# A change to a kernel

A Trainium2 kernel in raw Bass. Each change is traced through the code before it is run; then its result is given, and at the end why.

## The inputs

The reference program's inputs, by name, type and shape:

~~~text
L0_attn_x: float32 [4, 1024, 256]
L0_attn_wq: float32 [256, 256]
L0_attn_wk: float32 [256, 256]
L0_attn_wv: float32 [256, 256]
L0_attn_wo: float32 [256, 256]
L0_ffn_router_w: float32 [256, 8]
L0_ffn_router_b: float32 [8]
L0_ffn_w1: float32 [8, 256, 1024]
L0_ffn_b1: float32 [8, 1024]
L0_ffn_w2: float32 [8, 1024, 256]
L0_ffn_b2: float32 [8, 256]
L0_c: float32 [4, 256]
L0_wmod: float32 [256, 1536]
~~~

## The kernel

This version passes the check below. Parts that the changes do not touch are left out, as marked.

~~~python
from contextlib import ExitStack
import concourse.bass as bass
from concourse import mybir
ALU = mybir.AluOpType
ACT = mybir.ActivationFunctionType
AX = mybir.AxisListType
F32 = mybir.dt.float32
BF16 = mybir.dt.bfloat16
I32 = mybir.dt.int32
U32 = mybir.dt.uint32
P = 128
B, T, D = 4, 1024, 256
N = B * T
NT = T // P
NTALL = N // P
KD = D // P
NH, HD = 16, 16
HG = 4
NG = NH // HG
# ... lines 20 to 27 left out
def build_kernel(nc, x, wq, wk, wv, wo, router_w, router_b, w1, b1, w2, b2, c, wmod, out):
    with ExitStack() as ctx:
        def sb(name, shape, dt=F32):
            return ctx.enter_context(nc.sbuf_tensor(name, shape, dt))
        def sem(name):
            return ctx.enter_context(nc.semaphore(name))
# ... lines 34 to 70 left out
        s_const, s_cload, s_mload, s_wload = sem("s_const"), sem("s_cload"), sem("s_mload"), [sem(f"s_wload{i}") for i in range(3)]
        s_ld, s_tab, s_mload2 = sem("s_ld"), sem("s_tab"), sem("s_mload2")
        x_v = x.rearrange("b (n p) d -> b p n d", p=P)
        out_v = out.rearrange("b (n p) d -> b p n d", p=P)
        h_v = h_table.rearrange("(b n p) d -> b p n d", b=B, p=P)
        fst = ExitStack()
        def sf(name, shape, dt=F32):
            return fst.enter_context(nc.sbuf_tensor(name, shape, dt))
        PB = 4
        st = sf("st", [P, NT, 6])
        mv = sf("mv", [P, NT, 2])
        var_e = sf("var_e", [P, NT])
        rstd = sf("rstd", [P, NT])
        st2 = sf("st2", [P, NT, 6])
        mv2 = sf("mv2", [P, NT, 2])
        var_e2 = sf("var_e2", [P, NT])
        rstd2 = sf("rstd2", [P, NT])
        y_mx = sf("y_mx", [P, 2, NT, 3 * NH])
        y_cnt = sf("y_cnt", [P, NT])
        y_ext = sf("y_ext", [P, 3])
# ... lines 91 to 100 stand in the diff
        qk = sf("qk", [P, NT, 2 * NH, HD])
        vv = sf("vv", [P, 2, NT, NH, HD + 1])
        k_st = sf("k_st", [P, 2, NT, HG, 2, HD])
        q_st = sf("q_st", [P, 2, NT, HG, 2, HD])
        o_tok = sf("o_tok", [P, NT, NH, HD])
        RUN = 256
        mx = sf("mx", [P, RUN])
        qm = sf("qm", [P, 2, RUN], BF16)
        k_far = sf("k_far", [P, T], BF16)
        k_max = sf("k_max", [P, 1])
        k_max1 = sf("k_max1", [P, 1])
        over = sf("over", [P, P], BF16)
        k_not = sf("k_not", [P, T], BF16)
        minus1 = sf("minus1", [P, 1], BF16)
        left = sf("left", [P, T], BF16)
        kd = sf("kd", [P, 2, T])
        ks = sf("ks", [P, 2, P])
        qx = sf("qx", [P, 2, T])
        uq = sf("uq", [P, T], BF16)
        q_has = sf("q_has", [P, P], BF16)
        z_rank = sf("z_rank", [P, P])
        wk_r = sf("wk_r", [P, P], BF16)
        kb = sf("kb", [P, P])
        k_one = sf("k_one", [P, HG, P])
        k_opp = sf("k_opp", [P, HG, P], BF16)
        lw = sf("lw", [P, HG, P], BF16)
        neg_in = sf("neg_in", [P, HG, P], BF16)
        p_buf = sf("p_buf", [P, PB, HG, 512])
        o_sb = sf("o_sb", [P, 512])
        o_inv = sf("o_inv", [P, 4, HG])
        n_lo = sf("n_lo", [P, 1])
        z_lo = sf("z_lo", [P, 4, HG])
        good = sf("good", [P, 5])
        c_t = sf("c_t", [P, KD, B])
        g_abs = sf("g_abs", [P, 2 * KD * B])
        carry = sf("carry", [P, 1])
# ... lines 137 to 145 stand in the diff
        logit = sf("logit", [P, NT, E])
        l_max = sf("l_max", [P, NT])
        lt = sf("lt", [P, 2 * P])
        onesz = sf("onesz", [P, HG, P], BF16)
        sgn = sf("sgn", [P, 1])
        identb = sf("identb", [P, P], BF16)
        take = sf("take", [P, P], BF16)
        upto = sf("upto", [P, P], BF16)
        tie = sf("tie", [P, P])
        thr_w = sf("thr_w", [P, P])
        back = sf("back", [P, P], BF16)
        part_r = sf("part_r", [P, P])
        partner = sf("partner", [P, P], BF16)
        kinds = sf("kinds", [P, P], BF16)
        TINY = 1e-30
# ... lines 161 to 168 stand in the diff
        f_kp, f_cnr, f_uq, f_wk, f_pv, f_O, f_osb = (sem(n) for n in (
            "f_kp", "f_cnr", "f_uq", "f_wk", "f_pv", "f_O", "f_osb"))
        f_otok, f_x2, f_woga, f_h2, f_hev, f_lm, f_lexp, f_lt = (sem(n) for n in (
            "f_otok", "f_x2", "f_woga", "f_h2", "f_hev", "f_lm", "f_lexp", "f_lt"))
        f_good, f_goods, f_flag, f_hout = (sem(n) for n in ("f_good", "f_goods", "f_flag", "f_hout"))
        f_outl = [sem("f_outl0"), sem("f_outl1")]
        f_csig, f_ct, f_mod01, f_mraw, f_mod = (sem(n) for n in ("f_csig", "f_ct", "f_mod01", "f_mraw", "f_mod"))
        f_x0 = [sem("f_x0_0"), sem("f_x0_1")]
        f_cexp, f_wt, f_n0 = sem("f_cexp"), sem("f_wt"), sem("f_n0")
        f_pr, f_out, f_var2, f_rstd2 = (sem(n) for n in ("f_pr", "f_out", "f_var2", "f_rstd2"))
        UNITS = (((1, 128, 384), (3, 384, 128)), ((0, 0, 512),), ((2, 256, 256), (6, 768, 256)), ((4, 512, 512),),
                 ((0, 512, 512),), ((1, 512, 512),), ((2, 512, 512),), ((3, 512, 512),), ((5, 640, 384), (7, 896, 128)))
        NU = len(UNITS)
        GA = B * NG
        FIRST = (1, 4)
        ring_at, m_at, pv_at = {}, {}, {}
        DIAG = (0, 1, 2, 3, 8)
        def tri_of(gi, u):
            return len(DIAG) * gi + DIAG.index(u) + 1
        def buf(u):
            q = ring_at[u] % 3
            return ps[:, 2 * q:2 * q + 2, :]
        def full_of(u):
            return f_full[ring_at[u] % 3], ring_at[u] // 3 + 1
        def free_of(u):
            return f_free[ring_at[u] % 3], ring_at[u] // 3 + 1
        def heads(g):
# ... lines 196 to 205 stand in the diff
        def norm_group(b):
            return 1 if b == LAST - 1 else 3
        def halves(b):
# ... lines 209 to 217 stand in the diff
            return 2 * n + 3 + (kind[0] == "Q")
        with nc.Block() as blk:
            @blk.tensor
            def _(pe):
                def begin(u):
                    i = ring_at[u] = len(ring_at)
                    if i >= 3:
                        pe.wait_ge(f_free[i % 3], i // 3)
                def m_begin(k):
                    i = m_at[k] = len(m_at)
                    if i:
                        pe.wait_ge(f_mfree, i)
                def m_drained(k):
                    pe.wait_ge(f_mfree, m_at[k] + 1)
                def turn_c():
                    m_begin(("C",))
                    pe.wait_ge(s_const, 1)
# ... lines 235 to 272 left out
                def turn_x(b, half):
                    u = ("T", b, half)
                    begin(u)
                    for t in range(4 * half, 4 * half + 4):
                        pe.wait_ge(f_xhat, NT * b + t + 1)
# ... lines 278 to 280 left out
                def project(b, t):
                    u = ("Y", b, t)
                    begin(u)
                    pe.wait_ge(f_hT, 2 * b + t // 4 + 1)
# ... lines 285 to 323 left out
                def scores(gi, u):
# ... lines 325 to 333 left out
                    for i, t0, w in UNITS[u]:
                        run = max(min(RUN - t0, w), 0)
                        last = (i, t0, w) == UNITS[u][-1]
                        for h in range(HG):
# ... lines 338 to 340 left out
                            m = pe.matmul(o, key, qx[r, par, t0:t0 + w], start=True, stop=not run)
                            if h % 2 and last and not run:
                                m.then_inc(full_of(("S", gi, u, h // 2))[0], 1)
                        for h in range(HG * (run > 0)):
                            r = slice(32 * h, 32 * h + 32)
                            o = buf(("S", gi, u, h // 2))[:, h % 2, lo:lo + run]
                            m = pe.matmul(o, over[r, :], qm[r, par, t0:t0 + run], start=False, stop=True)
# ... lines 348 to 363 left out
                def values(gi, u, i, c, lo, t0, w, first=False):
                    o = t0 - 512 * c
                    for h in range(HG):
                        m = pe.matmul(ps[32 * h:32 * h + HD + 1, 6, o:o + w], vv[:, (gi // NG) % 2, i, HG * (gi % NG) + h, :],
                                      p_of(gi, u)[:, h, lo:lo + w], start=first, stop=False, skip_group_check=True)
                    return m
                def pv(gi, u):
# ... lines 371 to 373 left out
                    else:
                        for a in range(2):
                            pe.wait_ge(*free_of(("Z", gi, c, a) if u in FIRST else ("S", gi, u, a)))
# ... lines 377 to 428 left out
                def project_o(b, half):
                    u = ("P", b, half)
                    begin(u)
                    pe.wait_ge(*free_of(("OT", b, half)))
# ... lines 433 to 446 left out
                def logits(b, hs):
                    m_begin(("L", b, hs))
                    for half in hs:
                        pe.wait_ge(*free_of(("HT", b, half)))
# ... lines 451 to 483 left out
                for gi in range(GA):
# ... lines 485 to 487 left out
                    tiles = pre and g in (1, 2)
                    t0 = 4 * (g - 1)
# ... lines 490 to 501 left out
                    if tiles:
                        project(b + 1, t0)
# ... lines 504 to 513 left out
                    if tiles:
                        project(b + 1, t0 + 1)
# ... lines 516 to 532 left out
                    if tiles:
                        project(b + 1, t0 + 2)
# ... lines 535 to 551 left out
                    if tiles:
                        project(b + 1, t0 + 3)
# ... lines 554 to 583 left out
            def _(sp):
# ... lines 585 to 609 left out
                sp.dma_start(rb_sb[:, :], router_b.rearrange("(o e) -> o e", o=1).to_broadcast([P, E])).then_inc(s_ld, 16)
# ... lines 611 to 637 left out
            def _(pool):
                def first_rstd(b, half):
                    ts = slice(4 * half, 4 * half + 4)
                    pool.wait_ge(f_var, 2 * b + half + 1)
                    pool.tensor_tensor(rstd[:, ts], var_e[:, ts], half_neg[:, ts], ALU.pow)
                    pool.drain().then_inc(f_rstd, 1)
# ... lines 644 to 648 left out
                def stage(n):
# ... lines 650 to 653 left out
                        pool.wait_ge(f_stage, 4)
                    for dst, lo in ((k_st, NH), (q_st, 0)):
                        for s in range(2):
                            m = pool.tensor_copy(dst[:, n % 2, :, :, s, :], qk[:, :, lo + HG * g:lo + HG * g + HG, :])
                        m.then_inc(f_stage, 1)
                def tri(gi, u):
                    for a in range(2):
                        pool.wait_ge(*free_of(("Z", gi, 0, a) if u == 1 else ("S", gi, u, a)))
                    lo = 0
                    for i, t0, w in UNITS[u]:
                        if t0 == P * i:
                            p = p_of(gi, u)[:, :, lo:lo + P]
                            m = pool.affine_select(p, p, [[0, HG], [1, P]], ALU.is_ge, 0.0, base=0, channel_multiplier=-1)
                        lo += w
                    m.then_inc(f_tri, 1)
                def keep(b, t):
                    pool.wait_ge(f_one, NT * b + t + 1)
# ... lines 671 to 679 stand in the diff
                pool.memset(rw_sb[:, :, :], 0.0)
                pool.drain()
                pool.affine_select(ident[:, :], ident[:, :], [[-1, P]], ALU.not_equal, 1.0, base=0,
                                   channel_multiplier=1)
                pool.drain().then_inc(s_const, 1)
                pool.memset(ones_f[:, :], 1.0)
                pool.iota(first_of[:, :], [[-1, HD]], base=HD, channel_multiplier=0,
                          allow_small_or_imprecise_dtypes=True)
                pool.iota(iota_lo[:, :], [[1, 32]], base=0, channel_multiplier=0,
                          allow_small_or_imprecise_dtypes=True)
                pool.iota(iota_hi[:, :], [[1, 16]], base=0, channel_multiplier=0,
                          allow_small_or_imprecise_dtypes=True)
                pool.iota(p_col[:, :], [[0, 1]], base=0, channel_multiplier=1,
                          allow_small_or_imprecise_dtypes=True)
                pool.iota(tile_no[:, :], [[P, NTALL]], base=0, channel_multiplier=0,
                          allow_small_or_imprecise_dtypes=True)
                pool.memset(over[:, :], -0.625)
# ... lines 697 to 704 left out
                pool.memset(vv[:, :, :, :, HD:HD + 1], 1.0)
# ... lines 706 to 715 left out
                    lo = 32 * h
                    pool.affine_select(part_r[:, lo + HD:lo + 32], part_r[:, lo + HD:lo + 32], [[-1, HD]],
                                       ALU.not_equal, 1.0, base=-lo, channel_multiplier=1)
                    pool.affine_select(part_r[:, lo:lo + HD], part_r[:, lo:lo + HD], [[-1, HD]],
                                       ALU.not_equal, 1.0, base=-lo - HD, channel_multiplier=1)
                pool.drain().then_inc(f_const, 1)
                first_rstd(0, 1)
                for t in range(NT):
                    keep(0, t)
                for k in range(15):
                    for m in range(3):
                        pool.memset(bit_u[:, k, m:m + 1], (m + 1) << (28 - 2 * k))
                    pool.memset(bit_f[:, k:k + 1], float(1 << (28 - 2 * k)))
                for gi in range(GA):
                    b, g = divmod(gi, NG)
                    pre, post = b + 1 < B, b > 0
                    tiles = pre and g in (1, 2)
# ... lines 733 to 744 stand in the diff
                    tri(gi, 3)
                    if g == 0 or g == 3 and pre:
                        stage(gi + 2)
                    if tiles:
                        keep(b + 1, t0 + 1)
                    if g == 1 and pre:
                        first_rstd(b + 1, 1)
                    if tiles:
                        keep(b + 1, t0 + 2)
                        keep(b + 1, t0 + 3)
                    if g == 2 and pre:
                        stage(gi + 2)
                    tri(gi, 8)
                    if g == 0:
                        stage(gi + 3)
                pool.wait_ge(s_const, 2)
# ... lines 761 to 765 left out
            def _(act):
                def take_w(i):
                    act.wait_ge(*full_of(("WT", i)))
                    for w in ((0, 1), (2,))[i]:
                        act.activation(w_t[:, :, w * D:(w + 1) * D],
                                       buf(("WT", i))[:, w % 2, :].rearrange("p (k d) -> p k d", k=KD), ACT.Copy).then_inc(f_wt, 1)
                    act.drain().then_inc(free_of(("WT", i))[0], 1)
                def take_mod_cols():
                    act.wait_ge(*full_of(("MT",)))
                    act.activation(mod_t[:, 2:6, :, :], buf(("MT",))[:, 0, 0:4 * KD * B].rearrange(
                        "p (j k b) -> p j k b", j=4, k=KD), ACT.Copy).then_inc(free_of(("MT",))[0], 1)
                def take_mod_rows():
                    act.wait_ge(*full_of(("MR",)))
                    act.activation(mod_rows[:, 0:2 * D], buf(("MR",))[0:B, 0, :], ACT.Copy)
                    act.activation(g_row, buf(("MR",))[0:B, 1, 0:D], ACT.Copy).then_inc(free_of(("MR",))[0], 1)
                    act.drain().then_inc(f_mraw, 1)
                def stage_half(half):
                    act.wait_ge(f_keep, 4 * half + 4)
                    ts = slice(4 * half, 4 * half + 4)
                    for dst, lo in ((k_st, NH), (q_st, 0)):
                        for s in range(2):
                            m = act.activation(dst[:, 0, ts, :, s, :], qk[:, ts, lo:lo + HG, :], ACT.Copy)
                        m.then_inc(f_stage, 1)
                def evict_y(b, t):
                    u = ("Y", b, t)
# ... lines 791 to 809 stand in the diff
                    if kind == "K0":
                        act.activation(ks[:, n % 2, :], ps[:, 7, 0:P], ACT.Identity, scale=sgn[:, :])
                    out_r = kd[:, n % 2, lo:lo + 512] if kind[0] == "K" else qx[:, n % 2, lo:lo + 512]
                    act.activation(out_r, ps[:, 7, :], ACT.Relu, scale=sgn[:, :]).then_inc(f_mfree, 1)
                def exps(gi, u):
                    j = NU * gi + u - PB
                    if j >= 0:
                        act.wait_ge(f_pv, pv_at[j // NU, j % NU])
                    for a in range(2):
                        w = ("S", gi, u, a)
                        act.wait_ge(*full_of(w))
                        act.activation(p_of(gi, u)[:, 2 * a:2 * a + 2, :], buf(w), ACT.Exp, scale=0.25).then_inc(free_of(w)[0], 1)
                def out_bank(gi, c):
                    i = 2 * gi + c
                    act.wait_ge(f_O, i + 1)
                    if i:
                        act.wait_ge(f_mfull, m_at["O", (i - 1) // 2, (i - 1) % 2] + 1)
                    act.activation(o_sb[:, :], ps[:, 6, :], ACT.Copy).then_inc(f_osb, 1)
                def evict_t(kind, b, half):
                    u = (kind, b, half)
                    act.wait_ge(*full_of(u))
                    act.activation(o_t[:, :, 512 * half:512 * half + 512], buf(u), ACT.Copy).then_inc(free_of(u)[0], 1)
                def take_logits(b, hs):
                    act.wait_ge(f_mfull, m_at["L", b, hs] + 1)
                    w = P * len(hs)
                    act.activation(lt[:, 0:w], ps[:, 7, 0:w], ACT.Copy).then_inc(f_mfree, 1)
                    act.drain().then_inc(f_lt, 1)
                def router_exp(b, hs):
                    ts = slice(4 * hs[0], 4 * hs[-1] + 4)
                    act.wait_ge(f_lm, b + 1 + (b == LAST) * hs[-1])
                    act.activation(logit[:, ts, :], logit[:, ts, :], ACT.Exp).then_inc(f_lexp, 1)
                act.wait_ge(s_cload, 16)
                act.activation(c_sig, c_sb, ACT.Exp, scale=-1.0)
                act.drain().then_inc(f_cexp, 1)
                take_w(0)
                take_w(1)
# ... lines 846 to 859 stand in the diff
                rows("Q1", 0)
                for gi in range(GA):
                    b, g = divmod(gi, NG)
                    n = gi + 1
                    more, pre, post = n < GA, b + 1 < B, b > 0
                    tiles = pre and g in (1, 2)
                    t0 = 4 * (g - 1)
                    exps(gi, 0)
                    exps(gi, 1)
                    if gi == 0:
                        take_mod_rows()
                    if more:
                        rows("K0", n)
                    if tiles:
                        evict_y(b + 1, t0)
                    if gi:
                        out_bank(gi - 1, 1)
                    exps(gi, 2)
                    if more:
# ... lines 879 to 885 stand in the diff
                    if more:
                        rows("Q0", n)
                    if g == 0 and post:
                        evict_t("OT", b - 1, 0)
                    exps(gi, 5)
                    if more:
                        rows("Q1", n)
# ... lines 893 to 899 stand in the diff
                    exps(gi, 6)
                    if post and g == norm_group(b - 1):
# ... lines 902 to 916 stand in the diff
                evict_t("OT", LAST, 1)
                evict_t("HT", LAST, 0)
                take_logits(LAST, (0,))
                evict_t("HT", LAST, 1)
                router_exp(LAST, (0,))
                take_logits(LAST, (1,))
                router_exp(LAST, (1,))
            @blk.vector
            def _(dve):
                def m_full(k):
                    dve.wait_ge(f_mfull, m_at[k] + 1)
                def constants():
                    dve.memset(ps[:, 6, :], 0.0).then_inc(f_n0, 1)
                    dve.memset(onesz[:, :, :], 0.0)
                    dve.memset(minus1[:, :], -1.0)
                    dve.drain()
# ... lines 933 to 935 left out
                    dve.tensor_reduce(sgn[:, :], ident[:, :].rearrange("p (h s d) -> p s h d", s=2, d=HD)[:, 0], AX.XY, ALU.add)
# ... lines 937 to 943 left out
                def router_constants():
                    dve.tensor_reduce(e_of_q[:, :], ident[:, :].rearrange("p (a e) -> p e a", e=E), AX.X, ALU.add)
                    dve.drain()
                    dve.tensor_copy(same_e[:, :].rearrange("p (a e) -> p a e", e=E),
                                    e_of_q[:, :].unsqueeze(1).to_broadcast([P, P // E, E]))
# ... lines 949 to 982 left out
                def first_half_keys():
# ... lines 984 to 987 left out
                    dve.tensor_tensor_scan(left[:, h], k_not[:, h], minus1[:, :].to_broadcast([P, 512]), TOPK + 0.5,
# ... lines 989 to 993 left out
                    dve.scalar_tensor_tensor(k_one[:, :, :], kd[:, 0, 0:P].unsqueeze(1).to_broadcast([P, HG, P]), 0.0,
                                             onesz[:, :, :], ALU.is_gt, ALU.mult)
                    dve.scalar_tensor_tensor(k_opp[:, :, :], ks[:, 0, :].unsqueeze(1).to_broadcast([P, HG, P]), 0.0,
# ... lines 997 to 1004 left out
                def second_half_keys():
# ... lines 1006 to 1010 left out
                    dve.tensor_tensor_scan(left[:, h], k_not[:, h], minus1[:, :].to_broadcast([P, 512]), carry[:, :],
                                           ALU.add, ALU.add)
                    dve.drain()
                    dve.tensor_reduce(k_max1[:, :], kd[:, 0, RUN:T], AX.X, ALU.max)
# ... lines 1015 to 1027 left out
                def norm_stats(b, half):
# ... lines 1029 to 1039 left out
                    dve.tensor_scalar(var_e[:, ts], mv[:, ts, 1], EPS, None, ALU.add).then_inc(f_var, 1)
                def normalize(b, half):
                    dve.wait_ge(f_rstd, 2 * b + half + 1)
                    for t in range(4 * half, 4 * half + 4):
                        dve.tensor_scalar(x_in[:, t % 4, :], x_in[:, t % 4, :] if b else xr[:, t, 0:D], mv[:, t, 0:1], rstd[:, t:t + 1],
                                          ALU.subtract, ALU.mult).then_inc(f_xhat, 1)
                def modulate(b, half):
                    u = ("T", b, half)
                    dve.wait_ge(*full_of(u))
                    v = ("Y", b - 1, NT - 1 if b > 1 else 3) if half == 0 else ("Y", b, 3)
                    if b:
                        dve.wait_ge(*full_of(v))
                    for k in range(KD):
                        m = dve.tensor_scalar(h_of(b, half)[:, k, :], buf(u)[:, k, :], mod_t[:, 1, k, b:b + 1], mod_t[:, 0, k, b:b + 1],
                                              ALU.mult, ALU.add)
                    dve.drain().then_inc(free_of(u)[0], 1)
                    dve.nop().then_inc(f_hT, 1)
# ... lines 1057 to 1076 stand in the diff
                    dve.tensor_tensor(y_lo[:, :], y_lo[:, :], y_ext[:, 1:2], ALU.min)
                    dve.tensor_tensor(y_most[:, :], y_most[:, :], y_ext[:, 2:3], ALU.max)
                    dve.drain()
                def key_counts(n):
                    kx = kd[:, n % 2, :]
                    dve.wait_ge(f_mfree, m_at["K1", n] + 1)
                    dve.tensor_scalar(k_not[:, :], kx, 0.0, None, ALU.is_le)
                    dve.drain()
                    dve.tensor_tensor_scan(left[:, :], k_not[:, :], minus1[:, :].to_broadcast([P, T]), TOPK + 0.5,
                                           ALU.add, ALU.add)
                    dve.drain().then_inc(f_cnr, 1)
                def keys(n):
                    par = n % 2
                    kx = kd[:, par, :]
                    dve.tensor_tensor_scan(mx[:, :], kx[:, 0:RUN], kx[:, 0:RUN], 0.0, ALU.max, ALU.max)
                    dve.tensor_reduce(k_max1[:, :], kx[:, RUN:T], AX.X, ALU.max)
                    dve.tensor_scalar(k_far[:, :], k_not[:, :], -FAR, None, ALU.mult)
                    dve.tensor_tensor(n_lo[:, :], n_lo[:, :], left[:, T - 1:T], ALU.min)
                    dve.scalar_tensor_tensor(kb[:, :], k_not[:, 0:P], FAR, kx[:, 0:P], ALU.mult, ALU.add)
                    dve.scalar_tensor_tensor(k_one[:, :, :], kx[:, 0:P].unsqueeze(1).to_broadcast([P, HG, P]), 0.0,
                                             onesz[:, :, :], ALU.is_gt, ALU.mult)
                    dve.scalar_tensor_tensor(k_opp[:, :, :], ks[:, par, :].unsqueeze(1).to_broadcast([P, HG, P]), 0.0,
# ... lines 1099 to 1117 left out
                def losers(n):
                    b, g = divmod(n, NG)
                    m_full(("D", n))
                    for h in range(HG):
                        j = NH + HG * g + h
                        m = dve.scalar_tensor_tensor(lw[:, h, :], ps[:, 7, h * P:(h + 1) * P], y_mx[:, b % 2, 0, j:j + 1],
                                                     tie[:, :], ALU.subtract, ALU.is_lt)
                    m.then_inc(f_mfree, 1)
                def negatives(n):
                    m_full(("W", n))
                    dve.tensor_tensor(neg_in[:, :, :], ps[:, 7, :].rearrange("p (h t) -> p h t", h=HG),
                                      thr_w[:, :].unsqueeze(1).to_broadcast([P, HG, P]), ALU.is_ge).then_inc(f_mfree, 1)
                def mask(gi, c, a):
                    u = ("Z", gi, c, a)
                    dve.wait_ge(*free_of(("S", gi, FIRST[c], a)))
                    dve.wait_ge(*full_of(u))
                    pb = p_of(gi, FIRST[c])[:, 2 * a:2 * a + 2, :]
                    dve.scalar_tensor_tensor(pb, buf(u), 1.0, pb, ALU.is_gt, ALU.mult).then_inc(free_of(u)[0], 1)
                def out_rows_of(gi, c):
# ... lines 1137 to 1141 left out
                    dve.tensor_tensor(o_tok[:, 4 * c:4 * c + 4, heads(gi % NG), :], o4[:, :, :, 0:HD],
                                      o_inv[:, :, :].unsqueeze(3).to_broadcast([P, 4, HG, HD]), ALU.mult).then_inc(f_mfree, 1)
                    if gi % NG == NG - 1:
                        dve.drain().then_inc(f_otok, 1)
                def gate_weights(b):
                    if b == 0:
                        dve.wait_ge(s_ld, 16 * 3)
                    dve.tensor_copy(pick_b[:, :], ident[0:B, b:b + 1].to_broadcast([B, P]))
# ... lines 1150 to 1158 left out
                def residual(b, half):
# ... lines 1160 to 1164 left out
                    dve.tensor_tensor(x4, buf(u).rearrange("p a (t d) -> p (a t) d", d=D), x4, ALU.add).then_inc(free_of(u)[0], 1)
# ... lines 1166 to 1201 left out
                def router_max(b, hs):
# ... lines 1203 to 1205 left out
                    for a in range(len(hs)):
                        lg = ps[:, 7, a * P:(a + 1) * P].rearrange("p (j e) -> p j e", j=4)[:, :, 0:E]
                        dst = logit[:, ts, :].rearrange("p (j a) e -> p a j e", a=len(hs))[:, a]
                        m = dve.tensor_tensor(dst, lg, rb_sb[:, :].unsqueeze(1).to_broadcast([P, 4, E]), ALU.add)
                    m.then_inc(f_mfree, 1)
                    dve.drain()
                    dve.tensor_reduce(l_max[:, ts], logit[:, ts, :], AX.X, ALU.max)
                    dve.drain()
                    dve.tensor_tensor(logit[:, ts, :], logit[:, ts, :], l_max[:, ts].unsqueeze(2).to_broadcast([P, n, E]),
                                      ALU.subtract)
                    dve.drain().then_inc(f_lm, 1)
                def router_share(b, hs):
# ... lines 1218 to 1220 left out
                    dve.tensor_reduce(l_max[:, ts], logit[:, ts, :], AX.X, ALU.add)
# ... lines 1222 to 1224 left out
                    dve.tensor_tensor(xr[:, ts, D:ROW], logit[:, ts, :], l_max[:, ts].unsqueeze(2).to_broadcast([P, n, E]),
                                      ALU.mult)
                    dve.tensor_tensor(probs[:, b * NT + ts.start:b * NT + ts.stop, :], logit[:, ts, :],
                                      l_max[:, ts].unsqueeze(2).to_broadcast([P, n, E]), ALU.mult)
                    dve.drain().then_inc(f_pr, 1)
                def good_rows():
                    dve.tensor_reduce(y_ext[:, 0:1], z_lo[:, :, :], AX.XY, ALU.min)
# ... lines 1232 to 1236 left out
                    dve.tensor_scalar(good[:, 4:5], y_most[:, :], 3.0 * NH, None, ALU.is_le)
                    dve.drain().then_inc(f_good, 1)
                def flag():
                    m_full(("F",))
                    dve.tensor_reduce(good[0:1, 0:1], ps[0:1, 7, 0:5], AX.X, ALU.add).then_inc(f_mfree, 1)
# ... lines 1242 to 1263 left out
                for gi in range(GA):
# ... lines 1265 to 1267 left out
                    tiles = pre and g in (1, 2)
                    t0 = 4 * (g - 1)
# ... lines 1270 to 1282 left out
                    if tiles:
                        one_feature(b + 1, t0)
# ... lines 1285 to 1298 left out
                    if tiles:
                        one_feature(b + 1, t0 + 1)
# ... lines 1301 to 1307 left out
                    if tiles:
                        one_feature(b + 1, t0 + 2)
# ... lines 1310 to 1321 left out
                    if tiles:
                        one_feature(b + 1, t0 + 3)
# ... lines 1324 to 1359 left out
        y_abs = sg("y_abs", [P, 2, 3 * NH, HD])
        y_val = sg("y_val", [P, 2, 3 * NH, HD])
        y_max = sg("y_max", [P, 3 * NH])
        y_eq = sg("y_eq", [P, 3 * NH, HD], BF16)
        y_ord = sg("y_ord", [P, 3 * NH, HD], BF16)
        y_first = sg("y_first", [P, 3 * NH], BF16)
        y_one = sg("y_one", [P, 2, 3 * NH, HD], BF16)
        qkv = sg("qkv", [P, NT, 3, NH, HD])
# ... lines 1368 to 1380 left out
        o_tok = sg("o_tok", [P, NT, NH, HD])
# ... lines 1382 to 1389 left out
        s_causal = sem("s_causal")
        s_x, s_xr = sem("s_x"), sem("s_xr")
        s_x_free, s_xr_free = sem("s_x_free"), sem("s_xr_free")
        s_var, s_rstd = sem("s_var"), sem("s_rstd")
        s_xhat, s_xT, s_hT, s_qkv = sem("s_xhat"), sem("s_xT"), sem("s_hT"), sem("s_qkv")
        s_yev, s_one, s_keep = sem("s_yev"), sem("s_one"), sem("s_keep")
        s_stage, s_rT, s_rows, s_qt = sem("s_stage"), sem("s_rT"), sem("s_rows"), sem("s_qt")
        s_S, s_m, s_p, s_pk, s_pT, s_pts, s_O = (sem(n) for n in
                                                ("s_S", "s_m", "s_p", "s_pk", "s_pT", "s_pts", "s_O"))
        s_otok, s_oT, s_oev, s_Y, s_x2 = (sem(n) for n in ("s_otok", "s_oT", "s_oev", "s_Y", "s_x2"))
        s_woga, s_woT, s_bc = (sem(n) for n in ("s_woga", "s_woT", "s_bc"))
        s_h2, s_h2T, s_h2ev, s_log, s_lm, s_lexp = (sem(n) for n in
                                                    ("s_h2", "s_h2T", "s_h2ev", "s_log", "s_lm", "s_lexp"))
        s_pr, s_out, s_var2, s_rstd2 = (sem(n) for n in ("s_pr", "s_out", "s_var2", "s_rstd2"))
        with nc.Block() as blk:
# ... lines 1405 to 1424 left out
            def _(pool):
                general = pool.value_load(bad_f[0:1, 0:1])
                with pool.If(general == 1):
# ... lines 1428 to 1433 left out
                    with pool.Fori(0, B) as b:
# ... lines 1435 to 1437 left out
                        for t in range(NT):
# ... lines 1439 to 1441 left out
                            pool.tensor_tensor(qkv[:, t].rearrange("p j h d -> p (j h) d"), y_val[:, t % 2],
                                               y_one[:, t % 2], ALU.mult).then_inc(s_keep, 1)
# ... lines 1444 to 1448 left out
            def _(act):
                general = act.value_load(bad_f[0:1, 0:1])
                with act.If(general == 1):
                    with act.Fori(0, B) as b:
                        for t in range(NT):
# ... lines 1454 to 1457 left out
                            act.activation(y_abs[:, t % 2].rearrange("p h d -> p (h d)"), y, ACT.Abs)
                            act.activation(y_val[:, t % 2].rearrange("p h d -> p (h d)"), y, ACT.Copy).then_inc(s_yev, 1)
                        with act.Fori(0, NG) as g:
                            gi = b * NG + g
                            act.wait_ge(s_rT, gi + 1)
                            act.activation(q_rows[:, :], ps[:, 0:2, :].rearrange("p a b -> p (a b)"), ACT.Copy)
                            act.activation(k_rows[:, :], ps[:, 2:4, :].rearrange("p a b -> p (a b)"),
                                           ACT.Copy).then_inc(s_rows, 1)
                            with act.Fori(0, NT) as i:
                                for j in range(HG):
# ... lines 1468 to 1472 left out
                                    act.activation(prob_t[:, :, :].rearrange("p a b -> p (a b)"),
                                                   ps[:, 6:8, :].rearrange("p a b -> p (a b)"), ACT.Copy).then_inc(s_pts, 1)
                        for t in range(NT):
                            act.wait_ge(s_oT, NT * b + t + 1)
                            act.activation(o_t[:, t % 2].rearrange("p k t -> p (k t)"), ps[:, t % 2, 0:KD * P],
                                           ACT.Copy).then_inc(s_oev, 1)
                        for t in range(NT):
                            act.wait_ge(s_h2T, NT * b + t + 1)
                            act.activation(h_t[:, t % 2].rearrange("p k t -> p (k t)"), ps[:, 4 + t % 2, 0:KD * P],
                                           ACT.Copy).then_inc(s_h2ev, 1)
# ... lines 1483 to 1580 left out
            def _(dve):
                general = dve.value_load(bad_f[0:1, 0:1])
                with dve.If(general == 1):
# ... lines 1584 to 1587 left out
                    with dve.Fori(0, B) as b:
                        dve.tensor_copy(mod_b[:, :, :], mod_t[:, :, :, bass.ds(b, 1)].rearrange("p j k o -> p j (k o)"))
                        dve.tensor_copy(pick_b[:, :], ident[0:B, bass.ds(b, 1)].to_broadcast([B, P]))
# ... lines 1591 to 1611 left out
                        for t in range(NT):
# ... lines 1613 to 1620 left out
                            a = y_abs[:, t % 2]
                            dve.tensor_reduce(y_max[:, :], a, AX.X, ALU.max)
                            dve.drain()
                            dve.tensor_tensor(y_eq[:, :, :], a, y_max[:, :].unsqueeze(2).to_broadcast([P, 3 * NH, HD]),
                                              ALU.is_equal)
                            dve.drain()
                            dve.tensor_tensor(y_ord[:, :, :], y_eq[:, :, :], first_of[:, :].unsqueeze(1).to_broadcast([P, 3 * NH, HD]), ALU.mult)
                            dve.drain()
                            dve.tensor_reduce(y_first[:, :], y_ord[:, :, :], AX.X, ALU.max)
                            dve.drain()
                            dve.tensor_tensor(y_one[:, t % 2], y_ord[:, :, :],
                                              y_first[:, :].unsqueeze(2).to_broadcast([P, 3 * NH, HD]),
                                              ALU.is_equal)
# ... lines 1634 to 1637 left out
                        with dve.Fori(0, NG) as g:
# ... lines 1639 to 1646 left out
                            with dve.Fori(0, NT) as i:
# ... lines 1648 to 1650 left out
                                for j in range(HG):
# ... lines 1652 to 1667 left out
                                    dve.scalar_tensor_tensor(prob[:, :], work[:, :], TAKEN, prob[:, :], ALU.is_equal,
# ... lines 1669 to 1701 left out
                        dve.tensor_reduce(l_max[:, :], lg, AX.X, ALU.max)
                        dve.drain()
                        dve.tensor_tensor(logit[:, :, :], lg, l_max[:, :].unsqueeze(2).to_broadcast([P, NT, E]), ALU.subtract)
                        dve.drain().then_inc(s_lm, 1)
                        dve.wait_ge(s_lexp, b + 1)
                        dve.tensor_reduce(l_max[:, :], logit[:, :, :], AX.X, ALU.add)
# ... lines 1708 to 1710 left out
                        dve.tensor_tensor(h2p[:, :, D:ROW], logit[:, :, :], l_max[:, :].unsqueeze(2).to_broadcast([P, NT, E]),
# ... lines 1712 to 1757 left out
        s_gT, s_gq, s_cnt, s_tot = sem("s_gT"), sem("s_gq"), sem("s_cnt"), sem("s_tot")
        s_held, s_off, s_sel, s_slT, s_oh, s_ids, s_idx = (sem(n) for n in (
            "s_held", "s_off", "s_sel", "s_slT", "s_oh", "s_ids", "s_idx"))
        s_b1in, s_b, s_b1T, s_b1 = sem("s_b1in"), sem("s_b"), sem("s_b1T"), sem("s_b1")
        s_w12 = [sem(f"s_w12_{i}") for i in range(WB)]
        s_g = [sem(f"s_g{e}") for e in range(E)]
        s_g0 = [sem(f"s_g0_{q}") for q in range(CC)]
        s_tT0 = sem("s_tT0")
        s_sc = sem("s_sc")
        s_tT, s_tt, s_L1, s_h1, s_L2, s_L2free, s_ctr = (sem(n) for n in (
            "s_tT", "s_tt", "s_L1", "s_h1", "s_L2", "s_L2free", "s_ctr"))
        L1_BANKS = (2, 3, 6)
        with nc.Block() as blk:
            @blk.sync
            def _(sp):
# ... lines 1773 to 1777 left out
                sp.dma_start(b2_sb[:, :, :].rearrange("p e d -> p (e d)"),
                             b2.rearrange("(o e) d -> o (e d)", o=1).to_broadcast([P, E * D])).then_inc(s_b, 16)
                sp.dma_start(gb_sb[:, :, :].rearrange("p b d -> p (b d)"),
                             gb_table.rearrange("(o b) d -> o (b d)", o=1).to_broadcast([P, B * D])).then_inc(s_b, 16)
# ... lines 1782 to 1894 left out
            def _(act):
                act.wait_ge(s_gT, 1)
                act.activation(gate_q[:, :, :], ps[:, 0, 0:2 * P].rearrange("p (a b) -> p a b", a=2),
                               ACT.Copy).then_inc(s_gq, 1)
                act.wait_ge(s_b1T, 1)
                act.activation(b1_t[:, :], ps[:, 1, 0:E * FO], ACT.Copy)
# ... lines 1901 to 1907 left out
            def _(dve):
# ... lines 1909 to 1919 left out
                def one_hots(e):
                    dve.tensor_tensor(oh_hi[:, e % 2, :, 0, :], slot_f[:, 0, :, e].unsqueeze(2).to_broadcast([P, NTALL, 16]),
                                      iota_hi[:, :].unsqueeze(1).to_broadcast([P, NTALL, 16]), ALU.is_equal)
                    dve.tensor_tensor(oh_lo[:, e % 2, :, :], slot_f[:, 1, :, e].unsqueeze(2).to_broadcast([P, NTALL, 32]),
                                      iota_lo[:, :].unsqueeze(1).to_broadcast([P, NTALL, 32]), ALU.is_equal)
                    dve.drain()
                    dve.tensor_tensor(oh_hi[:, e % 2, :, 1, :], oh_hi[:, e % 2, :, 0, :],
                                      tile_no[:, :].unsqueeze(2).to_broadcast([P, NTALL, 16]), ALU.mult)
# ... lines 1928 to 1938 left out
                def spread_gb(e):
# ... lines 1940 to 1944 left out
                    dve.tensor_tensor(of_b[:, e, :, :], bat[:, a, :].unsqueeze(2).to_broadcast([P, CC, B]),
                                      iota_hi[:, 0:B].unsqueeze(1).to_broadcast([P, CC, B]), ALU.is_equal)
# ... lines 1947 to 1980 left out
                for k in range(15):
                    dve.drain()
                    for m in range(3):
                        dve.tensor_scalar(junk[:, m, :], gates, cand[:, m:m + 1].bitcast(F32), None, ALU.is_ge,
                                          ALU.add, accum_out=cnt[:, m:m + 1])
                    dve.drain().then_inc(s_cnt, 1)
                    if k + 1 < 15:
                        dve.tensor_tensor(nxt[:, :], thr[:, :].to_broadcast([P, 3]), bit_u[:, k + 1, :], ALU.bitwise_or)
                    dve.wait_ge(s_tot, k + 1)
                    dve.tensor_scalar(reach[:, :], ps[:, 2, 0:3], float(CAP), None, ALU.is_ge, ALU.add,
                                      accum_out=reached[:, :])
# ... lines 1992 to 1994 left out
                    if k + 1 < 15:
                        dve.tensor_tensor(cand[:, :], nxt[:, :], step_u[:, :].to_broadcast([P, 3]), ALU.bitwise_or)
# ... lines 1997 to 1999 left out
                for i, (dst, op) in enumerate(((above, ALU.is_gt), (equal, ALU.is_equal))):
                    for a in range(2):
                        dve.tensor_scalar(dst[:, a, :], gate_q[:, a, :], t, None, op, ALU.add,
                                          accum_out=held[:, 2 * i + a:2 * i + a + 1])
# ... lines 2004 to 2067 left out
~~~

## The check

Each version is built for the chip and then run in the instruction-level simulator with its race detector on. The run must end, and the outputs must be finite and agree with the reference within bounds. A version can fail by a data race, a semaphore race, a deadlock, NaN or inf, wrong values, a read of memory that it has not written, or a refusal by the build. The simulator fills memory that was never written with NaN and refuses most reads of bytes that still belong to an earlier tile.

## Change 1, to the kernel above

~~~diff
--- before.py
+++ after.py
@@ -91,10 +91,8 @@
         y_hi = sf("y_hi", [P, 1])
         y_lo = sf("y_lo", [P, 1])
         y_most = sf("y_most", [P, 1])
-        y_abs1 = sf("y_abs", [P, 3 * NH, HD])
-        y_val1 = sf("y_val", [P, 3 * NH, HD])
-        y_one1 = sf("y_one", [P, 3 * NH, HD], BF16)
-        y_one2 = sf("y_one2", [P, 3 * NH, HD], BF16)
+        y_val = sf("y_val", [P, 2, 3 * NH, HD])
+        y_one = sf("y_one", [P, 2, 3 * NH, HD], BF16)
         x_in = sf("x_in", [P, 4, D])
         h_t = sf("h_t", [P, KD, 512])
         o_t = sf("o_t", [P, KD, T])
@@ -137,9 +135,7 @@
         flat_p = p_buf[:, :, :, :].rearrange("p a h c -> p (a h c)")
         wmod_sb = flat_p[:, 4096:4096 + KD * 6 * D].rearrange("p (k m) -> p k m", k=KD)
         w_nat = flat_p[:, 0:3 * KD * D].rearrange("p (w k c) -> p w k c", w=3, k=KD)
-        y_abs2 = flat_p[:, 1536:2304].rearrange("p (j d) -> p j d", d=HD)
         h_t2 = flat_p[:, 3072:3072 + KD * 512].rearrange("p (k t) -> p k t", k=KD)
-        y_val2 = flat_p[:, 2304:3072].rearrange("p (j d) -> p j d", d=HD)
         c_sb, c_sig, g_row, g_row2 = (o_t[0:B, 0, i * D:(i + 1) * D] for i in range(4))
         wo_ga = sf("wo_ga", [P, KD, D])
         bc = sf("bc", [P, 2 * D])
@@ -161,8 +157,8 @@
         FAR = 2.0 ** 60
         f_const, f_ones, f_tri = sem("f_const"), sem("f_ones"), sem("f_tri")
         f_x, f_xr, f_xfree = (sem(n) for n in ("f_x", "f_xr", "f_xfree"))
-        f_var, f_rstd, f_xhat, f_hT, f_yev, f_one, f_keep, f_cnt = (sem(n) for n in (
-            "f_var", "f_rstd", "f_xhat", "f_hT", "f_yev", "f_one", "f_keep", "f_cnt"))
+        f_var, f_rstd, f_xhat, f_hT, f_one, f_keep = (sem(n) for n in (
+            "f_var", "f_rstd", "f_xhat", "f_hT", "f_one", "f_keep"))
         f_full = [sem(f"f_full{i}") for i in range(3)]
         f_free = [sem(f"f_free{i}") for i in range(3)]
         f_mfull, f_mfree, f_stage = sem("f_mfull"), sem("f_mfree"), sem("f_stage")
@@ -196,10 +192,6 @@
             return slice(HG * g, HG * g + HG)
         def p_of(gi, u):
             return p_buf[:, (NU * gi + u) % PB]
-        def y_of(b, t):
-            if b == 0 and t % 2:
-                return y_abs2, y_val2, y_one2[:, :, :]
-            return y_abs1[:, :, :], y_val1[:, :, :], y_one1[:, :, :]
         def h_of(b, half):
             return h_t2 if b == 0 and half else h_t[:, :, :]
         LAST = B - 1
@@ -209,9 +201,6 @@
             return ((0,), (1,)) if b == LAST else ((0, 1),)
         def tiles_of(hs):
             return range(4 * hs[0], 4 * hs[-1] + 4)
-        def y_turn(b, t):
-            i = NT * b + t
-            return i if b else i - 1
         def staged(kind, n):
             if n == 0:
                 return 1 + (kind[0] == "Q") + 2 * int(kind[1])
@@ -671,9 +660,9 @@
                     pool.wait_ge(*free_of(("Y", b, t)))
                     if b and t == 0:
                         pool.drain()
-                    y_abs, y_val, y_one = y_of(b, t)
-                    pool.tensor_tensor(qk[:, t], y_val[:, 0:2 * NH], y_one[:, 0:2 * NH], ALU.mult)
-                    pool.tensor_tensor(vv[:, b % 2, t, :, 0:HD], y_val[:, 2 * NH:3 * NH], y_one[:, 2 * NH:3 * NH], ALU.mult)
+                    val, one = y_val[:, t % 2], y_one[:, t % 2]
+                    pool.tensor_tensor(qk[:, t], val[:, 0:2 * NH], one[:, 0:2 * NH], ALU.mult)
+                    pool.tensor_tensor(vv[:, b % 2, t, :, 0:HD], val[:, 2 * NH:3 * NH], one[:, 2 * NH:3 * NH], ALU.mult)
                     pool.drain().then_inc(f_keep, 1)
                 pool.memset(ident[:, :], 0.0)
                 pool.memset(half_neg[:, :], -0.5)
@@ -733,12 +722,12 @@
                     t0 = 4 * (g - 1)
                     if gi == 0:
                         stage(1)
+                    tri(gi, 0)
                     if g == 1 and post:
                         second_rstd(b - 1, (0, 1))
+                    tri(gi, 1)
                     if g == 0 and pre:
                         first_rstd(b + 1, 0)
-                    tri(gi, 0)
-                    tri(gi, 1)
                     if tiles:
                         keep(b + 1, t0)
                     tri(gi, 2)
@@ -791,19 +780,9 @@
                     i = NT * b + t
                     act.wait_ge(*full_of(u))
                     y = buf(u).rearrange("p a b -> p (a b)")[:, 0:3 * D]
-                    y_abs, y_val, y_one = y_of(b, t)
-                    if y_turn(b, t) > 0:
-                        act.wait_ge(f_one, y_turn(b, t))
-                        act.wait_ge(f_keep, y_turn(b, t))
-                    act.activation(y_abs.rearrange("p h d -> p (h d)"), y, ACT.Abs).then_inc(f_yev, 1)
-                    act.activation(y_val.rearrange("p h d -> p (h d)"), y, ACT.Copy).then_inc(free_of(u)[0], 1)
-                def count_kept(b, t):
-                    i = NT * b + t
-                    act.wait_ge(f_one, i + 1)
-                    y_abs, y_val, y_one = y_of(b, t)
-                    act.activation(y_abs.rearrange("p h d -> p (h d)"), y_one.rearrange("p j d -> p (j d)"),
-                                   ACT.Copy, accum_out=y_cnt[:, t:t + 1])
-                    act.drain().then_inc(f_cnt, 1)
+                    if i >= 2:
+                        act.wait_ge(f_keep, i - 1)
+                    act.activation(y_val[:, t % 2].rearrange("p h d -> p (h d)"), y, ACT.Copy).then_inc(free_of(u)[0], 1)
                 def rows(kind, n):
                     act.wait_ge(f_mfull, m_at[kind, n] + 1)
                     lo = 512 * int(kind[1])
@@ -846,14 +825,11 @@
                 evict_y(0, 0)
                 for t in range(1, 7):
                     evict_y(0, t)
-                    count_kept(0, t - 1)
                 stage_half(0)
                 evict_y(0, 7)
                 act.wait_ge(f_ones, 1)
                 rows("K0", 0)
                 rows("Q0", 0)
-                count_kept(0, 6)
-                count_kept(0, 7)
                 take_mod_cols()
                 stage_half(1)
                 rows("K1", 0)
@@ -879,7 +855,6 @@
                         rows("K1", n)
                     exps(gi, 3)
                     if tiles:
-                        count_kept(b + 1, t0)
                         evict_y(b + 1, t0 + 1)
                     exps(gi, 4)
                     out_bank(gi, 0)
@@ -893,7 +868,6 @@
                     if g == 0 and post:
                         evict_t("OT", b - 1, 1)
                     if tiles:
-                        count_kept(b + 1, t0 + 1)
                         evict_y(b + 1, t0 + 2)
                     if post and g == norm_group(b - 1):
                         evict_t("HT", b - 1, 0)
@@ -902,15 +876,12 @@
                         evict_t("HT", b - 1, 1)
                     exps(gi, 7)
                     if tiles:
-                        count_kept(b + 1, t0 + 2)
                         evict_y(b + 1, t0 + 3)
                     if gi == GA - 1:
                         evict_t("OT", LAST, 0)
                     if post and g == norm_group(b - 1):
                         take_logits(b - 1, (0, 1))
                     exps(gi, 8)
-                    if tiles:
-                        count_kept(b + 1, t0 + 3)
                     if post and g == norm_group(b - 1):
                         router_exp(b - 1, (0, 1))
                 out_bank(GA - 1, 1)
@@ -1057,20 +1028,18 @@
                     dve.nop().then_inc(f_xfree, 1)
                 def one_feature(b, t):
                     i = NT * b + t
-                    dve.wait_ge(f_yev, i + 1)
-                    y_abs, y_val, y_one = y_of(b, t)
-                    dve.tensor_reduce(y_mx[:, b % 2, t, :], y_abs, AX.X, ALU.max)
-                    dve.drain()
-                    if y_turn(b, t) > 0:
-                        dve.wait_ge(f_keep, y_turn(b, t))
-                        dve.wait_ge(f_cnt, y_turn(b, t))
-                    dve.tensor_tensor(y_one, y_abs,
-                                      y_mx[:, b % 2, t, :].unsqueeze(2).to_broadcast([P, 3 * NH, HD]),
-                                      ALU.is_equal).then_inc(f_one, 1)
+                    dve.wait_ge(*free_of(("Y", b, t)))
+                    val, one, mx_t = y_val[:, t % 2], y_one[:, t % 2], y_mx[:, b % 2, t, :]
+                    dve.tensor_reduce(mx_t, val, AX.X, ALU.max, apply_absolute_value=True)
+                    dve.drain()
+                    if i >= 2:
+                        dve.wait_ge(f_keep, i - 1)
+                    dve.scalar_tensor_tensor(one, val, 0.0, mx_t.unsqueeze(2).to_broadcast([P, 3 * NH, HD]),
+                                             ALU.mult, ALU.is_equal, accum_out=y_cnt[:, t:t + 1]).then_inc(f_one, 1)
                 def feature_limits(b):
+                    dve.drain()
                     dve.tensor_reduce(y_ext[:, 0:1], y_mx[:, b % 2, :, 0:2 * NH], AX.XY, ALU.max)
                     dve.tensor_reduce(y_ext[:, 1:2], y_mx[:, b % 2, :, 0:2 * NH], AX.XY, ALU.min)
-                    dve.wait_ge(f_cnt, NT * (b + 1))
                     dve.tensor_reduce(y_ext[:, 2:3], y_cnt[:, :], AX.X, ALU.max)
                     dve.drain()
                     dve.tensor_tensor(y_hi[:, :], y_hi[:, :], y_ext[:, 0:1], ALU.max)
~~~

### Trace

1. Hunks in order.
- SBUF: `y_abs1`, `y_val1`, `y_one1`, `y_one2` become `y_val` [P, 2, 48, 16] F32 and `y_one` [P, 2, 48, 16] BF16.
- `y_abs2`, `y_val2`, which were views into `p_buf`, go away.
- Semaphores `f_yev` and `f_cnt` are dropped.
- Helpers `y_of` and `y_turn` are dropped.
- `keep` multiplies slot `t % 2`.
- Pool loop: `tri(gi, 0)` moves before `second_rstd`, and `tri(gi, 1)` before `first_rstd`.
- `evict_y` makes one Copy instead of Abs plus Copy; `count_kept` and its calls go.
- `one_feature` reduces absolute values, then builds the one-hot and the count in one `scalar_tensor_tensor`.
- `feature_limits` gains a leading drain and loses the `f_cnt` wait.

2. Space. Before, per partition: `y_abs` 3072, `y_val` 3072, two one-hots of 1536, in total 9216 bytes. After: `y_val` 6144 and `y_one` 3072, in total 9216. There is no growth. The later `sg("y_val", ...)` already stood beside the fast phase's `sf("y_val", ...)`. This closes on the sums.

3. Slot reuse in `y_val`. Does the Copy for tile i overwrite a slot still being read? With t = 2, i = 2, ACT waits `f_keep >= 1`, so `keep(0, 0)` is finished. It had waited `f_one >= 1`, so the DVE readers of slot 0 were finished too. At b = 1, t = 0, i = 8: the wait is `f_keep >= 7`, which covers tile 6, the last user of slot 0. At i = 31 it is `f_keep >= 30`, covering tile 29. Each `keep` increments through `pool.drain().then_inc(f_keep, 1)`, so both multiplies are covered. Closed by `act.wait_ge(f_keep, i - 1)`.

4. Slot reuse in `y_one`. DVE for i = 2 writes slot 0 after `f_keep >= 1`. The old ACT reader, `count_kept`, no longer exists, so losing its `f_cnt` wait leaves no reader unguarded. Closed by `dve.wait_ge(f_keep, i - 1)`.

5. Who makes `val` ready for DVE? The Copy carries `.then_inc(free_of(u)[0], 1)`, and `one_feature` waits `*free_of(("Y", b, t))`. The threshold is the ring slot's own use number, `ring_at[u] // 3 + 1`. The next use of that slot begins in the tensor program only after `pe.wait_ge(f_free[i % 3], i // 3)`, so increments of one slot cannot overtake. `keep` used this wait already. No ambiguous increment appears here.

6. Read after write inside DVE. `tensor_reduce(mx_t, val, ..., apply_absolute_value=True)` is followed by `dve.drain()` before `mx_t` is read. `feature_limits` now begins with a drain, so the last `y_cnt` column and `y_mx` row have landed before being reduced. The Trainium skill's Vector page warns that a plain successor may read stale bytes; the explicit drains are what these lines put there against it. All these operands lie in SBUF and start at partition 0, so the different-quadrant hazard does not arise.

7. Pool order. `tri(gi, 1)` waits for the mask of unit 1 (`("Z", gi, 0, a)`), which DVE posts. Now `first_rstd(b + 1, 0)` comes after it. Does DVE wait `f_rstd` in `normalize(b + 1, 0)` before issuing `mask(gi, 0, a)`? The DVE loop order is left out, so a cycle can be neither shown nor excluded. `tri(gi, 0)` needs only scores released by ACT's `exps(gi, 0)`, so its move before `second_rstd` shows no cycle in the printed lines.

8. Arithmetic of the one-hot. The new line is `dve.scalar_tensor_tensor(one, val, 0.0, mx_t..., ALU.mult, ALU.is_equal, accum_out=...)`. Operand order is fixed by a passing line: `scalar_tensor_tensor(kb, k_not[:, 0:P], FAR, kx[:, 0:P], ALU.mult, ALU.add)` gives `k_not * FAR + kx`. So the new line computes `(val * 0.0) == mx_t`. With row values 0.3, -1.2 and 0.5, `mx_t` is 1.2, and every comparison is 0 == 1.2, false. The old line compared `|val|` with the maximum and marked -1.2. Is the product ever useful? Only when a whole head row is zero. For ordinary data `one` is therefore 0 at all 768 places, on every tile.

9. Consequence. `keep` writes `val * one`: `qk` and the feature part of `vv` become zero, possibly signed. The ones column of `vv` stays. An attention row's numerator is then zero in all 16 columns, so the attention contribution vanishes. The residual, the second norm, the router and the experts all see changed data.

10. Does the kernel notice and fall back on the general phase? `bad_f` selects it. `y_cnt` is 0, and `good[:, 4:5]` tests `y_most <= 3.0 * NH`: 0 <= 48 passes. `y_hi` and `y_lo` come from `y_mx`, still true maxima. For `n_lo`, the scan adds `k_not` and then -1, so each positive key lowers `left` by one. With all keys zero `k_not` is 1 and `left` stays at TOPK + 0.5, its largest value, so the running minimum shows no trouble.

11. The remaining guard is `z_lo`, the denominator minimum. `mask` keeps key tile 0 only where `buf(u)` exceeds 1.0, and `Z` is built in left-out lines. If zero queries make `Z` zero, queries 0 to 127 have an empty denominator; then the flag could start the general phase, which recomputes features from its own `y_abs` and could restore the result. The reciprocal and its guard are also left out, so an inf there is possible. None of this is settled by printed lines.

12. Weighing. Slot turns, drains and semaphore thresholds hold. The certain fault, on every schedule, is the multiplication by 0.0 where an absolute value was required: the one-hot is empty and the features vanish. The printed guards on maxima, counts and key numbers let it through; only the denominator guard could rescue the output. The forecast is finite but wrong values, with a fallback to the general phase as the main way to a pass and the Pool order as a smaller risk.

Verdict before the run: it gives wrong values (chance of passing: 21 in 100).

### Result

The version produced NaN or inf.

~~~text
NonfiniteError: o_inv has 8192 nonfinite elements, 25%
~~~

## Trying a fix

Step 8 found it: `(val * 0.0) == mx_t` marks nothing. Step 11's empty denominator follows: `o_inv` holds 2048 elements, and 25% is 512, one query tile over `HG` heads; the `to_broadcast` over `HD` = 16 makes that 8192. The comparison needs `|val|`.

~~~diff
--- before.py
+++ after.py
@@ -1036,5 +1036,5 @@
                         dve.wait_ge(f_keep, i - 1)
                     dve.scalar_tensor_tensor(one, val, 0.0, mx_t.unsqueeze(2).to_broadcast([P, 3 * NH, HD]),
-                                             ALU.mult, ALU.is_equal, accum_out=y_cnt[:, t:t + 1]).then_inc(f_one, 1)
+                                             ALU.abs_max, ALU.is_equal, accum_out=y_cnt[:, t:t + 1]).then_inc(f_one, 1)
                 def feature_limits(b):
                     dve.drain()
~~~

With `ALU.abs_max` and 0.0 the first stage gives the exact `|val|`, so the element that supplied `mx_t` matches it, `one` is filled again, and `y_cnt` counts the marks. Slots, drains and semaphore counts stay as traced. The remaining risks are a build that refuses this operator in `scalar_tensor_tensor`, and the Pool order of step 7; the failed run ended in a value error, which neither shows nor excludes a deadlock. A pass is likely. Chance of passing: 90 in 100.

The patched version was refused by the build.

~~~text
DOES NOT COMPILE: (TensorScalarPtr: I-6235)Source Kernel "kernel:"File "kernel.py",line 1037 [INTERNAL_ERROR] [NCC_IXCG864] ISA check failed
 6# 0x000055F9D2B8559B in bin/walrus_driver
[cut]
~~~

### A second try, on top of the first

The first cause was not disproved; its patch fell short, as the build refuses the instruction at line 1037, the `scalar_tensor_tensor` of `one_feature`. The run with `ALU.mult` there got past the build, so the operator is likely what the `ISA check failed` rejects. The rest of the message is cut. A repair has to find `|val| == mx_t` with operators that passing lines use. Comparing `val * -1.0` and `val * 1.0` with `mx_t` separately and adding the hits does this exactly. It needs a scratch. For `b == 0`, `flat_p[:, 1536:2304]` was the old `y_abs2`, idle until `exps(0, 0)`, which follows `f_keep` 8. Later, the other `y_one` slot serves once `keep` of tile i - 1 has read it, hence `f_keep >= i`, the old threshold.

~~~diff
--- before.py
+++ after.py
@@ -1034,7 +1034,12 @@
                     dve.drain()
                     if i >= 2:
-                        dve.wait_ge(f_keep, i - 1)
-                    dve.scalar_tensor_tensor(one, val, 0.0, mx_t.unsqueeze(2).to_broadcast([P, 3 * NH, HD]),
-                                             ALU.abs_max, ALU.is_equal, accum_out=y_cnt[:, t:t + 1]).then_inc(f_one, 1)
+                        dve.wait_ge(f_keep, i if b else i - 1)
+                    neg = y_one[:, (t + 1) % 2] if b else flat_p[:, 1536:2304].rearrange("p (j d) -> p j d", d=HD)
+                    mx_all = mx_t.unsqueeze(2).to_broadcast([P, 3 * NH, HD])
+                    dve.scalar_tensor_tensor(neg, val, -1.0, mx_all, ALU.mult, ALU.is_equal)
+                    dve.scalar_tensor_tensor(one, val, 1.0, mx_all, ALU.mult, ALU.is_equal)
+                    dve.drain()
+                    dve.scalar_tensor_tensor(one, one, 1.0, neg, ALU.mult, ALU.add,
+                                             accum_out=y_cnt[:, t:t + 1]).then_inc(f_one, 1)
                 def feature_limits(b):
                     dve.drain()
~~~

Every operator now has a passing printed use, and products with 1.0 and -1.0 are exact, so each maximum is marked once whatever its sign. No SBUF is added, and the drain orders both hit maps before the sum. An all-zero head row would count twice, but its products stay zero. The risks are the accumulator's semantics, the mixed F32 and BF16 operands for `b == 0`, and the unproved Pool order of step 7. A pass is likely. Chance of passing: 82 in 100.

The patched version passed the check.

The run bears out the cause: with the hits of both signs restored, outputs agree and the nonfinite values are gone. The patched version was not run on a chip. The patch cures the fault but gives up two things: the single fused comparison and count, and, for `b > 0`, a tile of slack in `y_one`. A pass does not prove the accumulated `y_cnt`, since too low a count also passes `is_le`. That `flat_p[:, 1536:2304]` is idle rested partly on left-out lines.

## Why change 1 failed

A fused `(in0 op0 scalar) op1 in1` compares only what its first stage passes on; the `kb` line shows that operand order. Multiplied by 0.0, no value can meet a nonzero maximum. Before the change, ACT wrote `|y|` through `ACT.Abs` and a `tensor_tensor` compared that tile with its own maximum, so both signs matched. A chip would compute the same empty one-hot; whether the general phase then rescues its output is not run.

The trace in hindsight. Step 8 found the fault; step 12 ranked its consequence wrongly. It forecast "finite but wrong values" and counted a fallback to the general phase as a way to a pass.

Step 9 said that the attention contribution vanishes, which assumes a nonzero denominator for every row. Step 11 corrected this in part: if `Z` is zero, "queries 0 to 127 have an empty denominator", and "an inf there is possible". Step 12 left the inf out of its forecast.

The check catches NaN or inf on the way. `o_inv` multiplies into `o_tok` in the fast phase, before `bad_f` can start the general one. `FIRST = (1, 4)`, `UNITS` and `ALU.is_gt` with 1.0 in `mask` made the empty denominator the case to weigh first, though the `Z` lines and the reciprocal that fills `o_inv` are unprinted.

The slot turns of steps 3 and 4 hold. The Pool order left open in step 7 also stands in the patched version, which passed.

To carry over. When a comparison is fused with a scalar operation, put one ordinary value through it. If a mask or one-hot comes out empty, follow it to every denominator before expecting finite results, because a check that refuses NaN or inf on the way fails before a later fallback can replace the values.
